# A change to a kernel

A Trainium2 kernel in raw Bass. Each change is traced through the code before it is run; then its result is given, and at the end why.

## The inputs

From the reference program:

~~~python
kernel_name = 'mk_lm_tower_d1_tok_ids2048_r4_fe0bb3'
~~~

The reference program's inputs, by name, type and shape:

~~~text
x: int32 [2, 1024]
L0_tok_hot_token_ids: int32 [8000]
L0_tok_hot_emb_w: float32 [8000, 512]
L0_tok_cold_emb_w: float32 [24000, 128]
L0_tok_proj_w: float32 [512, 128]
L0_attn_w_project: float32 [1536, 512]
L0_attn_w_out: float32 [512, 512]
L0_ffn_Wr: float32 [16, 512]
L0_ffn_bias: float32 [16]
L0_ffn_Wg: float32 [16, 512, 256]
L0_ffn_Wu: float32 [16, 512, 256]
L0_ffn_Wd: float32 [16, 256, 512]
L0_ffn_sWg: float32 [512, 256]
L0_ffn_sWu: float32 [512, 256]
L0_ffn_sWd: float32 [256, 512]
~~~

## The kernel

This version passes the check below. Parts that the changes do not touch are left out, as marked.

~~~python
from contextlib import ExitStack
import concourse.bass as bass
from concourse import mybir
F32 = mybir.dt.float32
F32R = mybir.dt.float32r
BF16 = mybir.dt.bfloat16
I32 = mybir.dt.int32
U32 = mybir.dt.uint32
ALU = mybir.AluOpType
ACT = mybir.ActivationFunctionType
AX = mybir.AxisListType
P = 128
VOCAB, NUM_HOT, NUM_COLD = 32000, 8000, 24000
BATCH, SEQ, D = 2, 1024, 512
T = BATCH * SEQ
NT = T // P
KC = D // P
LATENT = 128
HEADS, HD = 16, 32
GROUPS, GH = HEADS // 4, 4
ATT_SCALE = float(HD) ** -0.5
QT = SEQ // P
LN_EPS = 1e-5
E, TOPK, FF = 16, 2, 256
W_EPS = 1e-9
HI = VOCAB // 256
HOT_P, HOT_C = 125, 64
# ... lines 28 to 38 stand in the diff
class Chain:
    def __init__(self, eng, sem, start=0):
        self.eng, self.sem, self.n = eng, sem, start
    def __call__(self, ins):
        ins.then_inc(self.sem, 1)
        self.n = self.n + 1
        self.eng.wait_ge(self.sem, self.n)
def build(nc, a, out):
    ctx = ExitStack()
    with ctx:
        def sb(name, shape, dt=F32, where=ctx):
            return where.enter_context(nc.sbuf_tensor(name, shape, dt))
        def sem(name):
            return ctx.enter_context(nc.semaphore(name))
        ident = sb("ident", [P, P])
        ident_bf = sb("ident_bf", [P, P], BF16)
# ... lines 55 to 57 left out
        iota_bf = sb("iota_bf", [P, 256], BF16)
        half_neg = sb("half_neg", [P, 1])
        iota_e = sb("iota_e", [P, E])
        iota_p128 = sb("iota_p128", [P, T // P])
        iota_j = sb("iota_j", [P, TILES])
        iota_f = sb("iota_f", [P, P])
        tok_no1 = sb("tok_no1", [P, NT])
        upto_e = sb("upto_e", [P, E, E])
        psum = ctx.enter_context(nc.psum_tensor("psum", [P, 8, 512], F32))
        def bank(i, n=1):
            return psum[:, i:i + n, :].rearrange("p a n -> p (a n)")
        xn2_dram = nc.dram_tensor("xn2_scratch", [T, D], F32, kind="Internal").ap()
        h_dram = nc.dram_tensor("h_scratch", [T, D], F32, kind="Internal").ap()
        xnT = sb("xnT", [P, KC, T])
        tok_ctx = ExitStack()
        tk = lambda name, shape, dt=F32: sb(name, shape, dt, tok_ctx)
        oh_hi = tk("oh_hi", [HOT_P, HOT_C, HI], BF16)
        oh_hi_row = tk("oh_hi_row", [HOT_P, HOT_C, HI], BF16)
        oh_lo = tk("oh_lo", [HOT_P, HOT_C, 256], BF16)
        row_over_chunk = tk("row_over_chunk", [HOT_P, HOT_C])
        hot_ids = tk("hot_ids", [HOT_P, HOT_C], I32)
        tok_ids = tk("tok_ids", [P, NT], I32)
        hot_f = tk("hot_f", [HOT_P, HOT_C])
        hot_wrap = tk("hot_wrap", [HOT_P, HOT_C])
        hot_hi = tk("hot_hi", [HOT_P, HOT_C])
        hot_lo = tk("hot_lo", [HOT_P, HOT_C])
        hot_i = tk("hot_i", [HOT_P, 2, HOT_C], I32)
        row64 = tk("row64", [HOT_P, 1])
        chunk1 = tk("chunk1", [HOT_P, HOT_C])
        tok_f = tk("tok_f", [P, NT])
        tok_wrap = tk("tok_wrap", [P, NT])
        tok_i = tk("tok_i", [P, 3, NT], I32)
        tok_hi = tk("tok_hi", [P, NT])
        tok_lo = tk("tok_lo", [P, NT])
        seen = tk("seen", [HI, 256])
        seen_n = tk("seen_n", [HI, 1])
        seen_b = tk("seen_b", [HI, 1], BF16)
        rank_i = tk("rank_i", [HI, 3, 256], I32)
        tab_a = tk("tab_a", [HI, 512], BF16)
        tab_b = tk("tab_b", [HI, 256], BF16)
        tab_c = tk("tab_c", [HI, 1], BF16)
        tok_oh = tk("tok_oh", [P, NT, HI], BF16)
        tok_ohT = tk("tok_ohT", [HI, NT, P], BF16)
        prod = tk("prod", [P, 2, 2, 256])
        below = tk("below", [P, NT])
        hot_no = tk("hot_no", [P, NT])
        tmp_a = tk("tmp_a", [P, NT])
        tmp_b = tk("tmp_b", [P, NT])
        hot_row = tk("hot_row", [P, NT], I32)
        cold_row = tk("cold_row", [P, NT], I32)
        projT = tk("projT", [LATENT, D])
        tk("stack_room", [P, HOT_C * 256 - HOT_C * 2], BF16)
        hot_all = tk("hot_all", [P, NT, D])
        cold_all = tk("cold_all", [P, NT, LATENT])
        hot_vec = [hot_all[:, i, :] for i in range(NT)]
        cold_lat = [cold_all[:, i, :] for i in range(NT)]
        cold_T = tk("cold_T", [P, 2, P])
        stats = tk("stats", [P, 2, 6])
        mv = tk("mv", [P, 2, 2])
        rstd = tk("rstd", [P, 2])
        xn = tk("xn", [P, 2, D])
        tok_ctx.close()
        attnT = sb("attnT", [P, GROUPS * T])
        att_ctx = ExitStack()
        ak = lambda name, shape, dt=F32: sb(name, shape, dt, att_ctx)
        w_unit = ak("w_unit", [P, KC, 3 * P])
        full = ak("full", [P, 2, 512])
        part_hi = ak("part_hi", [P, 2, SEQ], F32R)
        part_lo = ak("part_lo", [P, 2, SEQ], F32R)
        q_stack, k_stack, v_unit = [], [], []
        for b in range(BATCH):
            v_unit.append(ak(f"v_unit{b}", [P, QT, P]))
# ... lines 130 to 250 left out
        s_w = sem("unit_weights_loaded")
        s_fill = sem("projection_ready")
        s_fact = sem("projection_copied_by_act")
        s_fdve = sem("projection_copied_by_dve")
        s_hi = sem("high_parts_ready")
        s_lo = sem("low_parts_ready")
        s_stack = [sem(f"stacks_loaded{b}") for b in range(BATCH)]
        s_S = sem("scores_ready")
        s_M = sem("row_max_ready")
        s_E = sem("probs_ready")
        s_T = sem("probs_turned")
        s_Ca = sem("probsT_copied_by_act")
        s_Cd = sem("probsT_copied_by_dve")
        s_Zr = sem("z_reciprocal_ready")
        s_Z = sem("z_inverse_ready")
        s_PV = sem("heads_summed")
        s_ZR = sem("z_rows_ready")
        s_AT = sem("attnT_ready")
# ... lines 269 to 289 left out
        s_looked = sem("lookup_reduced")
# ... lines 291 to 295 left out
        s_cvec = sem("cold_projected")
        s_h = sem("h_ready")
        s_hst = sem("h_stored")
# ... lines 299 to 302 left out
        s_xC = sem("xnT_ready")
        block = ctx.enter_context(nc.Block())
        BATCHES = 4
        PER = NT // BATCHES
        HEAD = 16
        STACKED = 16 * 8 * GH
        STEPS = QT * GH
        FILLS = 6
# ... lines 311 to 317 left out
        def bank_no(i, h, k):
            return banks.index((i, h, k))
        def copies(e, upto):
            return sum(copier(*x) == e for x in banks[:upto])
        def wait_bank_free(pe, u, n):
            m = n - 2
            x = banks[m % UB]
            v = u if m >= 0 else u - 1
            e = copier(*x)
            pe.wait_ge(s_Ca if e == "act" else s_Cd, HEAD + v * UCOPY[e] + copies(e, m % UB + 1))
        def load_w(sp, g):
            sp.dma_start(w_unit[:, :, :], a["wqkv"][g] if isinstance(g, int) else
                         a["wqkv"][bass.ds(g, 1), :, :, :].rearrange("o p k n -> (o p) k n")).then_inc(s_w, 16)
        def stack(sp, u, b, sides=(0, 1), first=False):
            if not first:
# ... lines 333 to 339 stand in the diff
                    for h in range(GH):
                        sp.dma_start(st[32 * r:32 * r + 32, h, :].bitcast(F32),
                                     src[32 * h:32 * h + 32, side, :].bitcast(F32)).then_inc(s_stack[b], 16)
        def att_sp(sp):
            def group(g, last):
                stack(sp, 2 * g + 1, 1)
                if not last:
                    sp.wait_ge(s_fill, HEAD + 2 * FILLS * (g + 1))
                    load_w(sp, g + 1)
                    stack(sp, 2 * g + 2, 0)
# ... lines 350 to 355 stand in the diff
            c = slice(half * 512, half * 512 + 512)
            pool.wait_ge(s_fact if side == 0 else s_fdve, HEAD + 3 * u + half + 1)
            if loaded is not None:
                pool.wait_ge(s_stack[1 - b], loaded)
            passed(pool)
            pool.tensor_copy(part_hi[:, side, c], full[:, side, :]).then_inc(s_hi, 1)
            pool.wait_ge(s_hi, HEAD + 4 * u + 2 * side + half + 1)
            pool.tensor_tensor(part_lo[:, side, c], full[:, side, :],
                               part_hi[:, side, c].bitcast(F32), ALU.subtract).then_inc(s_lo, 1)
        def att_pool(pool):
            def split(u, b, loaded):
                for side in range(2):
                    for half in range(2):
                        split_part(pool, u, b, side, half, loaded)
            def group(g, last):
# ... lines 371 to 376 left out
        def fill_evac(eng, who, u, f, b):
            src = bank(7)
            n = HEAD + FILLS * u + f + 1
            if f in (0, 1) and who == "act":
                eng.wait_ge(s_fill, n)
                eng.wait_ge(s_lo, HEAD + 4 * u + (f if f else -2))
                eng.activation(full[:, 0, :], src, ACT.Copy, scale=-ATT_SCALE).then_inc(s_fact, 1)
            if f in (2, 3) and who == "dve":
                eng.wait_ge(s_fill, n)
                eng.wait_ge(s_lo, HEAD + 4 * u + (3 if f == 3 else 0))
                eng.tensor_copy(full[:, 1, :], src).then_inc(s_fdve, 1)
            if f in (4, 5) and who == ("act", "dve")[f - 4]:
                eng.wait_ge(s_fill, n)
                eng.wait_ge(s_PV, HEAD + (u - 1) * QT)
                dst = v_unit[b][:, 4 * (f - 4):4 * (f - 4) + 4, :].rearrange("p a n -> p (a n)")
                if who == "act":
# ... lines 393 to 403 stand in the diff
                mm = pe.matmul(bank(7), w_unit[:, k, side * P:(side + 1) * P], xnT[:, k, t0:t0 + 512],
                               start=(k == 0), stop=(k == KC - 1), skip_group_check=True)
            else:
                t0 = b * SEQ + ((f - 4) * 4 + k) * P
                for c in range(KC):
                    mm = pe.matmul(bank(7)[:, k * P:(k + 1) * P], xnT[:, c, t0:t0 + P],
                                   w_unit[:, c, 2 * P:3 * P], start=(c == 0), stop=(c == KC - 1))
            if k == KC - 1:
                mm.then_inc(s_fill, 1)
        def att_pe(pe):
            def scores(u, b, n):
                i, h = n // GH, n % GH
                pe.wait_ge(s_E, HEAD + u * STEPS + n - 1)
                dst = bank(2 * (n % 2), 2)
                qs = q_stack[b][:, h, i * P:(i + 1) * P]
# ... lines 419 to 422 left out
            def turn(u, n):
                i, h = n // GH, n % GH
                pe.wait_ge(s_E, HEAD + u * STEPS + n + 1)
# ... lines 426 to 432 left out
            def heads(u, b, i):
                last = bank_no(i, GH - 1, turned_banks(i) - 1) + 1
                for e, s in (("act", s_Ca), ("dve", s_Cd)):
                    pe.wait_ge(s, HEAD + u * UCOPY[e] + copies(e, last))
                pe.wait_ge(s_AT, HEAD + u * QT + i)
                for j in range(i + 1):
                    for h in range(GH):
                        pe.matmul(bank(6)[32 * h:32 * h + 32, 0:P], v_unit[b][:, j, 32 * h:32 * h + 32],
                                  probsT[i % 2][:, h, j * P:(j + 1) * P], start=(j == 0), stop=(j == i))
                pe.wait_ge(s_Z, HEAD + u * QT + i + 1)
                pe.transpose(bank(6)[:, P:2 * P], z_inv[:, i % 2, :, :].rearrange("p h d -> p (h d)"),
                             ident[:, :]).then_inc(s_PV, 1)
            def unit(u, b, g, prev, nxt):
                for n in range(STEPS):
                    if n + 1 < STEPS:
                        scores(u, b, n + 1)
                    elif nxt:
# ... lines 450 to 452 left out
                    elif prev:
                        turn(u - 1, STEPS - 1)
                    if nxt and 0 <= (n - 2) // 5 < FILLS and (n - 2) % 5 < KC:
                        fill_piece(pe, u + 1, 1 - b, (n - 2) // 5, (n - 2) % 5, 16 * (g + 1 + b))
                    if n % GH == 2:
                        if n > GH:
                            heads(u, b, n // GH - 1)
                        elif prev:
                            heads(u - 1, 1 - b, QT - 1)
            def first_scores(u, b, g):
                pe.wait_ge(s_stack[b], STACKED * (g + 1))
                pe.wait_ge(s_fact, HEAD + 3 * u + 3)
                pe.wait_ge(s_fdve, HEAD + 3 * u + 3)
# ... lines 466 to 475 left out
        def copy_turned(eng, who, u, n):
            i, h = n // GH, n % GH
            for k in range(turned_banks(i)):
# ... lines 479 to 485 left out
                if who == "act":
                    eng.copy(dst, src).then_inc(s_Ca, 1)
                else:
                    eng.tensor_copy(dst, src).then_inc(s_Cd, 1)
        def att_act(act):
            def exp(u, n):
                i, h = n // GH, n % GH
                act.wait_ge(s_M, HEAD + u * STEPS + n + 1)
# ... lines 494 to 498 left out
                act.wait_ge(s_Z, HEAD + u * QT + i - 1)
                act.activation(probs[n % PSLOTS][:, 0:(i + 1) * P], bank(2 * (n % 2), 2)[:, 0:(i + 1) * P], ACT.Exp,
                               bias=nmax[:, n % 4:n % 4 + 1], scale=-1.0,
                               accum_out=z_sum[:, i % 2, h:h + 1]).then_inc(s_E, 1)
            def z_row(u, i):
                act.wait_ge(s_PV, HEAD + u * QT + i + 1)
                act.wait_ge(s_AT, HEAD + u * QT + i - 1)
                act.copy(z_rows[:, i % 2, :], bank(6)[:, P:2 * P]).then_inc(s_ZR, 1)
            def unit(u, b, prev, nxt):
                for n in range(STEPS):
                    if n >= 2:
                        copy_turned(act, "act", u, n - 2)
                    elif prev:
                        copy_turned(act, "act", u - 1, STEPS + n - 2)
                    exp(u, n)
                    if nxt and (n - 2) % 5 == 4 % 5 and 0 <= (n - 2) // 5 - 0 < FILLS:
                        fill_evac(act, "act", u + 1, (n - 2) // 5 - 0, 1 - b)
                    if n % GH == 3:
                        if n > GH:
                            z_row(u, n // GH - 1)
                        elif prev:
# ... lines 520 to 529 left out
        def att_dve(dve):
            def row_max(u, n):
                i = n // GH
                dve.wait_ge(s_S, HEAD + u * STEPS + n + 1)
                dve.wait_ge(s_E, HEAD + u * STEPS + n - 3)
                dve.sem_inc(s_dpassed, 1)
                row = bank(2 * (n % 2), 2)[:, 0:(i + 1) * P]
                dve.tensor_tensor_reduce(out=row, in0=row, in1=mask_row[:, (QT - 1 - i) * P:QT * P], scale=1.0,
                                         scalar=3.0e38, op0=ALU.add, op1=ALU.min,
                                         accum_out=nmax[:, n % 4:n % 4 + 1]).then_inc(s_M, 1)
            def z_invert(u, i):
                dve.wait_ge(s_E, HEAD + u * STEPS + GH * i + GH)
                dve.wait_ge(s_PV, HEAD + u * QT + i - 1)
                dve.reciprocal(z_rec[:, i % 2, :], z_sum[:, i % 2, :]).then_inc(s_Zr, 1)
                dve.wait_ge(s_Zr, HEAD + u * QT + i + 1)
                dve.tensor_copy(z_inv[:, i % 2, :, :],
                                z_rec[:, i % 2, :].unsqueeze(2).to_broadcast([P, GH, HD])).then_inc(s_Z, 1)
            def normalize(u, b, i, g):
                dve.wait_ge(s_ZR, HEAD + u * QT + i + 1)
                dst = attnT[:, bass.ds(g * T + (b * SEQ + i * P), P)]
                dve.tensor_tensor(dst, bank(6)[:, 0:P], z_rows[:, i % 2, :], ALU.mult).then_inc(s_AT, 1)
            def unit(u, b, g, pg, nxt):
                for n in range(STEPS):
                    row_max(u, n)
                    if nxt and (n - 2) % 5 == 4 % 5 and 0 <= (n - 2) // 5 - 0 < FILLS:
                        fill_evac(dve, "dve", u + 1, (n - 2) // 5 - 0, 1 - b)
                    if n >= 2:
                        copy_turned(dve, "dve", u, n - 2)
                    elif pg is not None:
                        copy_turned(dve, "dve", u - 1, STEPS + n - 2)
                    if n % GH == 0:
                        if n:
                            z_invert(u, n // GH - 1)
                        elif pg is not None:
                            z_invert(u - 1, QT - 1)
                    if n % GH == 3:
                        if n > GH:
                            normalize(u, b, n // GH - 1, g)
                        elif pg is not None:
# ... lines 569 to 587 left out
        SHARED = NT
# ... lines 589 to 591 left out
        def moe_sp(sp):
            units = 2 * GROUPS
            sp.wait_ge(s_hst, 16 * NT)
            sp.wait_ge(s_fill, HEAD + FILLS * units)
            sp.wait_ge(s_stack[1], STACKED * GROUPS)
            sp.wait_ge(s_fact, HEAD + FILLS // 2 * units)
            sp.wait_ge(s_fdve, HEAD + FILLS // 2 * units)
# ... lines 599 to 607 left out
            sp.wait_ge(s_AT, ATT_DONE)
# ... lines 609 to 618 left out
            def ready(m, s):
                sp.wait_ge(s_wl[s], 32 * (m + 1))
                sp.sem_inc(s_wr, 1)
# ... lines 622 to 642 left out
        def moe_pool(pool):
            pool.wait_ge(s_wo, 16)
            for k in range(KC):
                pool.tensor_copy(wo_hi[:, k, :], wo[:, k, :]).then_inc(s_wohi, 1)
                pool.wait_ge(s_wohi, k + 1)
                pool.tensor_tensor(wo_lo[:, k, :], wo[:, k, :], wo_hi[:, k, :].bitcast(F32),
                                   ALU.subtract).then_inc(s_wolo, 1)
            def split_weights(c):
                w = (KC + 2) * D // NT
                part = lambda x: x.rearrange("p k n -> p (k n)")[:, c * w:(c + 1) * w]
                if c == 0:
                    pool.wait_ge(s_sw, 32)
                pool.tensor_copy(part(ws_hi[:, :, :]), part(ws_full[:, 0:KC + 2, :])).then_inc(s_wshi, 1)
                pool.wait_ge(s_wshi, c + 1)
                pool.tensor_tensor(part(ws_lo[:, :, :]), part(ws_full[:, 0:KC + 2, :]),
                                   part(ws_hi[:, :, :]).bitcast(F32), ALU.subtract).then_inc(s_wslo, 1)
            def split_rows(c):
# ... lines 660 to 668 left out
                pool.tensor_tensor(lo, src, hi.bitcast(F32), ALU.subtract).then_inc(s_xslo, 1)
# ... lines 670 to 713 left out
        def moe_act(act):
            def router_exp(q):
                r = slice(q * (NT // 2), (q + 1) * (NT // 2))
                act.wait_ge(s_shift, q + 1)
                act.activation(probs_e[:, r, :], logits[:, r, :], ACT.Exp).then_inc(s_exp, 1)
            def attention_high(c):
                if c >= 2:
                    act.wait_ge(s_op, c - 1)
                act.copy(at_hi[:, c % 2, :].rearrange("p (g n) -> p g n", g=GROUPS),
                         attn_tile(c)).then_inc(s_athi, 1)
            act.wait_ge(s_AT, ATT_DONE)
            for c in range(4):
                attention_high(c)
            for c in range(NT):
                act.wait_ge(s_x2T, c + 1)
                act.copy(xnT[:, :, c * P:(c + 1) * P],
# ... lines 730 to 740 left out
            def turn_copy(n, p):
# ... lines 742 to 744 left out
                act.copy(gated_T[:, p, :], bank(4 + p)[:, 0:FF]).then_inc(s_gC, 1)
            def turn_high(n):
# ... lines 747 to 749 left out
                act.copy(gs_hi[:, n % 2, :], bank(4 + n % 2)[:, 0:FF]).then_inc(s_gshi, 1)
# ... lines 751 to 754 left out
            def routed(m, s, first, added):
                n = SHARED + 2 * m + s
                q = 1 - s
                if first:
# ... lines 759 to 762 left out
                if not first:
                    y_scale(n - 1, q, added)
            def y_scale(n, q, added):
# ... lines 766 to 768 left out
                act.activation(y_sb[:, q, :], bank(6 + q), ACT.Copy,
                               scale=slot_w[:, bass.ds(n - SHARED, 1)]).then_inc(s_yc, 1)
# ... lines 771 to 780 left out
        def moe_dve(dve):
# ... lines 782 to 790 left out
            def norm2(c):
# ... lines 792 to 796 left out
                dve.tensor_scalar(xn2[:, s, :], acc[:, c, :], mv2[:, s, 0:1], rstd2[:, s:s + 1],
                                  ALU.subtract, ALU.mult).then_inc(s_xn2, 1)
# ... lines 799 to 805 left out
            def half_tiles(q):
                return slice(q * (NT // 2), (q + 1) * (NT // 2))
            def router_shift(q):
# ... lines 809 to 811 left out
                dve.tensor_tensor(logits[:, r, :], logits[:, r, :], over_e(row_red[:, r], NT // 2),
                                  ALU.subtract).then_inc(s_shift, 1)
            def router_probs(q):
# ... lines 815 to 818 left out
                step(dve.tensor_tensor(probs_e[:, r, :], probs_e[:, r, :], over_e(row_red[:, r], NT // 2), ALU.mult))
# ... lines 820 to 823 left out
            def attention_low(c):
                dve.wait_ge(s_athi, c + 1)
                if c == 0:
                    dve.wait_ge(s_AT, ATT_DONE)
# ... lines 828 to 830 left out
                dve.tensor_tensor(four[0], attn_tile(c), four[1].bitcast(F32), ALU.subtract).then_inc(s_atlo, 1)
# ... lines 832 to 847 left out
            def weights():
# ... lines 849 to 851 left out
                step(dve.tensor_tensor(w_top[:, :, :], top_v[:, :, 0:TOPK],
                                       w_sum[:, :].unsqueeze(2).to_broadcast([P, NT, TOPK]), ALU.mult))
# ... lines 854 to 858 left out
            def places():
# ... lines 860 to 866 left out
                step(dve.tensor_tensor(cmp_e[:, :, :], tiles_e[:, :].unsqueeze(1).to_broadcast(ee),
                                       upto_e[:, :, :], ALU.mult))
                step(dve.tensor_reduce(tiles_to[:, :], cmp_e[:, :, :], AX.X, ALU.add))
                step(dve.tensor_tensor(base_e[:, :], tiles_to[:, :], tiles_e[:, :], ALU.subtract))
                step(dve.tensor_scalar(base_e[:, :], base_e[:, :], float(P), None, ALU.mult))
                dve.tensor_copy(tiles_to_i[:, :], tiles_to[:, :]).then_inc(s_plan, 1)
            def choice_places():
# ... lines 874 to 876 left out
                for k in range(TOPK):
                    step(dve.tensor_tensor(pos_pick[:, :, :], oh_e[:, k, :, :], pos_all[:, :, :], ALU.mult))
# ... lines 879 to 889 left out
            def slot_onehots(n0, n1):
                for n in range(n0, n1):
# ... lines 892 to 896 left out
                    dve.tensor_scalar(slot_hi[:, r, 0, :], iota_j[:, :], pos_hlf[:, 0, k, c:c + 1],
                                      tok_no1[:, c:c + 1], ALU.is_equal, ALU.mult).then_inc(s_slot, 1)
                    dve.tensor_scalar(slot_hi[:, r, 1, :], iota_j[:, :], pos_hlf[:, 0, k, c:c + 1],
                                      w_top[:, c, k:k + 1], ALU.is_equal, ALU.mult).then_inc(s_slot, 1)
            def slot_tokens():
# ... lines 902 to 906 left out
                step(dve.tensor_scalar(slot_pad[:, :], slot_f[:, :], 0.0, pad_row[:, :], ALU.is_lt, ALU.mult))
                dve.tensor_tensor(slot_out[:, :], slot_pad[:, :], slot_f[:, :], ALU.add).then_inc(s_plan, 1)
            def gate(n, p):
# ... lines 910 to 912 left out
                dve.tensor_tensor(gated[:, p, :], silu_g[:, p, :], bank(2 + p)[:, FF:2 * FF],
                                  ALU.mult).then_inc(s_gated, 1)
            def turn_low(n):
                dve.wait_ge(s_gshi, n + 1)
                dve.tensor_tensor(gs_lo[:, n % 2, :], bank(4 + n % 2)[:, 0:FF], gs_hi[:, n % 2, :].bitcast(F32),
                                  ALU.subtract).then_inc(s_gC, 1)
# ... lines 919 to 946 left out
            def row_copy(m, s, first):
                dve.wait_ge(s_xT2, 2 * m + (s + 1))
                if not first:
# ... lines 950 to 965 left out
        def moe_pe(pe):
# ... lines 967 to 979 left out
            pe.wait_ge(s_AT, ATT_DONE)
# ... lines 981 to 1070 left out
            def turn_rows(m, s, first):
                pe.wait_ge(s_xg[s], 16 * (m + 1))
                if not first:
# ... lines 1074 to 1077 left out
            def routed(m, s, before, after):
                n = SHARED + 2 * m + s
                e = pe.value_load(tile_e_i[0:1, bass.ds(2 * m + s, 1)], min_val=0, max_val=E - 1)
                half = pe.snap(e % WRING)
# ... lines 1082 to 1085 left out
                rhs = lambda k: w_gu[:, bass.ds(half, 1), k, :].rearrange("p o n -> p (o n)")
# ... lines 1087 to 1098 left out
            def down_of(n, p, j, half):
# ... lines 1100 to 1104 left out
                for k in range(2):
                    mm = pe.matmul(bank(6 + p), gated_T[:, p, k * P:(k + 1) * P],
                                   w_dn[:, bass.ds(half, 1), k, :].rearrange("p o n -> p (o n)"), start=(k == 0),
# ... lines 1108 to 1119 left out
            turn_gated(SHARED + LAST, 0)
            down_of(SHARED + LAST, 0, LAST, expert_half(LAST))
        @block.sync
        def _(sp):
            sp.dma_start(hot_ids[:, :], a["hot_ids"]).then_inc(s_in, 16)
            sp.dma_start(tok_ids[:, :], a["tok_ids"]).then_inc(s_tok, 16)
            sp.dma_start(projT[:, :], a["projT"]).then_inc(s_proj, 16)
            sp.wait_ge(s_zeros, 1)
            per = NT // ZERO_PARTS
            for k in range(ZERO_PARTS):
                sp.dma_start(hot_all[:, k * per:(k + 1) * per, :],
                             xn[:, 0, :].unsqueeze(1).to_broadcast([P, per, D])).then_inc(s_zero, 16)
            sp.dma_start(cold_all[:, :, :],
                         xn[:, 0, 0:LATENT].unsqueeze(1).to_broadcast([P, NT, LATENT])).then_inc(s_zero, 16)
            sp.wait_ge(s_table, 1)
            load_w(sp, 0)
# ... lines 1136 to 1150 stand in the diff
            pool.memset(ones_bf[:, :], 1.0).then_inc(s_const, 1)
            pool.memset(half_neg[:, :], -0.5).then_inc(s_const, 1)
            pool.iota(iota_bf[:, :], pattern=[[1, 256]], base=0, channel_multiplier=0,
                      allow_small_or_imprecise_dtypes=True).then_inc(s_const, 1)
            pool.iota(row64[:, :], pattern=[[0, 1]], base=0, channel_multiplier=HOT_C,
                      allow_small_or_imprecise_dtypes=True).then_inc(s_const, 1)
            pool.iota(chunk1[:, :], pattern=[[1, HOT_C]], base=1, channel_multiplier=0,
                      allow_small_or_imprecise_dtypes=True).then_inc(s_const, 1)
            for m, pattern, base, rows in (
                    (iota_e, [[1, E]], 0, 0), (iota_p128, [[P, T // P]], 0, 0), (iota_j, [[1, TILES]], 0, 0),
                    (iota_f, [[1, P]], 0, 0), (tok_no1, [[P, NT]], 1, 1)):
                pool.iota(m[:, :], pattern=pattern, base=base, channel_multiplier=rows,
                          allow_small_or_imprecise_dtypes=True).then_inc(s_moec, 1)
            pool.memset(upto_e[:, :, :], 1.0).then_inc(s_moec, 1)
            pool.wait_ge(s_moec, 6)
            pool.affine_select(out=upto_e[:, :, :], in_=upto_e[:, :, :], compare_op=ALU.is_ge, fill=0.0, base=0,
# ... lines 1167 to 1172 left out
                               pattern=[[1, P]], channel_multiplier=-1).then_inc(s_const, 1)
            own = mask_row[:, (QT - 1) * P:QT * P]
            pool.affine_select(out=own, in_=own, compare_op=ALU.is_ge, fill=1e9, base=0,
                               pattern=[[-1, P]], channel_multiplier=1).then_inc(s_const, 1)
            pool.wait_ge(s_zero, 16 * (ZERO_PARTS + 1))
            for c in range(NT):
                pool.wait_ge(s_rows, c // PER + 1)
                pool.indirect_dma_start(
                    out=cold_lat[c][:, :], out_offset=None, in_=a["cold_emb"],
                    in_offset=bass.IndirectOffsetOnAxis(ap=cold_row[:, c:c + 1], axis=0),
                    bounds_check=NUM_COLD - 1, oob_is_err=False).then_inc(s_coldg[c], 16)
                pool.indirect_dma_start(
                    out=hot_vec[c][:, :], out_offset=None, in_=a["hot_emb"],
                    in_offset=bass.IndirectOffsetOnAxis(ap=hot_row[:, c:c + 1], axis=0),
                    bounds_check=NUM_HOT - 1, oob_is_err=False).then_inc(s_hotg[c], 16)
                if c >= LAG + 1:
# ... lines 1189 to 1203 stand in the diff
                act.wait_ge(s_ohhi, c + 1)
                act.activation(oh_hi_row[:, c, :], oh_hi[:, c, :], ACT.Copy,
                               scale=row_over_chunk[:, c:c + 1]).then_inc(s_row, 1)
            for k in range(2):
                act.wait_ge(s_tohT, k + 1)
                act.copy(tok_ohT[:, 8 * k:8 * k + 8, :].rearrange("p a n -> p (a n)"),
                         bank(2 + k).bitcast(BF16)[0:HI, :]).then_inc(s_tohC, 1)
            for c in range(NT + 3):
                if c < NT:
                    act.wait_ge(s_coldT, c + 1)
                    if c >= 2:
                        act.wait_ge(s_cvec, c - 1)
                    act.copy(cold_T[:, c % 2, :], bank(6 if c % 2 else 0)[:, 0:P]).then_inc(s_coldC, 1)
                if c >= 3:
                    t = c - 3
# ... lines 1219 to 1232 stand in the diff
            dve.tensor_scalar(row_over_chunk[:, :], row_over_chunk[:, :], row64[:, :], None,
                              ALU.mult).then_inc(s_ratio, 1)
            dve.wait_ge(s_in, 16)
            def split_ids(raw, f, wrap, ints, hi, lo, clamp):
                step(dve.tensor_copy(f[:, :], raw[:, :]))
                step(dve.tensor_scalar(wrap[:, :], f[:, :], 0.0, float(VOCAB), ALU.is_lt, ALU.mult))
                step(dve.tensor_tensor(f[:, :], f[:, :], wrap[:, :], ALU.add))
                if clamp:
                    step(dve.tensor_scalar(f[:, :], f[:, :], 0.0, float(VOCAB - 1), ALU.max, ALU.min))
                step(dve.tensor_copy(ints[:, 0, :], f[:, :]))
                step(dve.tensor_scalar(ints[:, 1, :], ints[:, 0, :], 255, None, ALU.bitwise_and))
                step(dve.tensor_copy(lo[:, :], ints[:, 1, :]))
                step(dve.tensor_scalar(ints[:, 0, :], ints[:, 0, :], 8, None, ALU.arith_shift_right))
                step(dve.tensor_copy(hi[:, :], ints[:, 0, :]))
            split_ids(hot_ids, hot_f, hot_wrap, hot_i, hot_hi, hot_lo, False)
            for c in range(HOT_C):
                dve.tensor_scalar(oh_hi[:, c, :], iota_bf[0:HOT_P, 0:HI], hot_hi[:, c:c + 1], float(c + 1),
                                  ALU.is_equal, ALU.mult).then_inc(s_ohhi, 1)
# ... lines 1251 to 1260 left out
            step(dve.tensor_scalar(seen[:, :], tb[0:HI, 0:256], 1.0, None, ALU.min))
            step(dve.tensor_reduce(seen_n[:, :], seen[:, :], AX.X, ALU.add))
            dve.tensor_copy(seen_b[:, :], seen_n[:, :]).then_inc(s_seen, 1)
            step(dve.tensor_scalar(tab_a[:, 256:512], tb[0:HI, 256:512], float(HOT_C * (HOT_P - 1)), None, ALU.min))
            step(dve.tensor_scalar(tab_b[:, :], tb[0:HI, 0:256], float(HOT_C), None, ALU.min))
            dve.wait_ge(s_base, 1)
            step(dve.tensor_copy(rank_i[:, 0, 0:1], bank(1)[0:HI, 0:1]))
            step(dve.tensor_scalar(rank_i[:, 1, 0:1], rank_i[:, 0, 0:1], 127, None, ALU.bitwise_and))
            step(dve.tensor_scalar(rank_i[:, 2, 0:1], rank_i[:, 0, 0:1], ~127, None, ALU.bitwise_and))
            step(dve.tensor_copy(tab_c[:, :], rank_i[:, 2, 0:1]))
            step(dve.tensor_tensor(seen[:, 0:1], seen[:, 0:1], rank_i[:, 1, 0:1], ALU.add))
            dve.tensor_copy(tab_a[:, 0:256], seen[:, :]).then_inc(s_tab, 1)
            def look_up(c):
                s = c % 2
                if c >= 2:
                    dve.wait_ge(s_looked, 2 * (c - 1))
# ... lines 1277 to 1283 stand in the diff
                dve.wait_ge(s_looked, 2 * (k + 1) * PER)
                step(dve.tensor_scalar(tmp_a[:, r], hot_no[:, r], 0.0, SKIP, ALU.is_equal, ALU.mult))
                step(dve.tensor_tensor(tmp_a[:, r], tmp_a[:, r], hot_no[:, r], ALU.add))
                dve.tensor_scalar(hot_row[:, r], tmp_a[:, r], -1.0, None, ALU.add).then_inc(s_dve, 1)
                step.n += 1
                step(dve.tensor_tensor(tmp_b[:, r], tok_f[:, r], below[:, r], ALU.subtract))
                step(dve.tensor_scalar(tmp_b[:, r], tmp_b[:, r], 0.0, float(NUM_COLD - 1), ALU.max, ALU.min))
                step(dve.tensor_scalar(tmp_a[:, r], hot_no[:, r], 0.0, SKIP, ALU.is_gt, ALU.mult))
                dve.tensor_tensor(cold_row[:, r], tmp_a[:, r], tmp_b[:, r], ALU.add).then_inc(s_rows, 1)
            def embed(c):
                s = c % 2
                dve.wait_ge(s_cvec, c + 1)
                dve.wait_ge(s_hotg[c], 16)
                hv = hot_vec[c]
                dve.tensor_tensor(hv[:, :], hv[:, :], bank(5 if s else 1), ALU.add).then_inc(s_h, 1)
                dve.wait_ge(s_h, c + 1)
                step(dve.bn_stats(stats[:, s, :], hv[:, :]))
                step(dve.bn_aggr(mv[:, s, :], stats[:, s, :]))
                dve.tensor_scalar(mv[:, s, 1:2], mv[:, s, 1:2], LN_EPS, None, ALU.add).then_inc(s_var, 1)
            def norm(c):
                s = c % 2
                dve.wait_ge(s_rstd, c + 1)
                if c >= 2:
# ... lines 1307 to 1323 stand in the diff
        def _(pe):
            for s in (s_S, s_T, s_fill, s_PV):
                pe.sem_inc(s, HEAD)
            pe.wait_ge(s_const, 9)
            for c in range(HOT_C):
                pe.wait_ge(s_ohlo, c + 1)
                pe.matmul(bank(0)[0:HI, 0:256], oh_hi[:, c, :], oh_lo[:, c, :],
                          start=(c == 0), stop=(c == HOT_C - 1), skip_group_check=True)
                pe.wait_ge(s_row, c + 1)
                mm = pe.matmul(bank(0)[0:HI, 256:512], oh_hi_row[:, c, :], oh_lo[:, c, :],
                               start=False, stop=(c == HOT_C - 1), skip_group_check=True)
            mm.then_inc(s_table, 1)
            for k in range(2):
                pe.wait_ge(s_toh, 8 * k + 8)
                for c in range(8):
                    mm = pe.transpose(bank(2 + k).bitcast(BF16)[0:HI, c * P:(c + 1) * P], tok_oh[:, 8 * k + c, :],
                                      ident_bf[:, :])
                mm.then_inc(s_tohT, 1)
            pe.wait_ge(s_seen, 1)
            pe.matmul(bank(1)[0:HI, 0:1], tri_bf[0:HI, 0:HI], seen_b[:, :], start=True,
# ... lines 1344 to 1358 stand in the diff
                    pe.wait_ge(s_coldg[c], 16)
                    if c >= 2:
                        pe.wait_ge(s_coldC, c - 1)
                    pe.transpose(bank(6 if c % 2 else 0)[:, 0:P], cold_lat[c][:, :],
                                 ident[:, :]).then_inc(s_coldT, 1)
                if 1 <= c <= NT:
# ... lines 1365 to 1371 stand in the diff
                              stop=True).then_inc(s_cvec, 1)
                if c >= 3:
                    t = c - 3
                    pe.wait_ge(s_xn, t + 1)
                    if t >= 2:
                        pe.wait_ge(s_xC, t - 1)
                    for k in range(KC):
# ... lines 1379 to 1388 stand in the diff
def layouts(f):
    import numpy as np
    c = np.ascontiguousarray
    def gate_up(wg, wu):
        return c(np.concatenate([wg, wu], -1).reshape(-1, KC, P, D).transpose(0, 2, 1, 3))
    def down(wd):
        return c(wd.reshape(-1, FF // P, P, D).transpose(0, 2, 1, 3))
    return {
        "tok_ids": c(f["x"].reshape(NT, P).T),
        "hot_ids": c(f["L0_tok_hot_token_ids"].reshape(HOT_P, HOT_C)),
        "hot_emb": c(f["L0_tok_hot_emb_w"]),
        "cold_emb": c(f["L0_tok_cold_emb_w"]),
        "projT": c(f["L0_tok_proj_w"].T),
        "wqkv": c(f["L0_attn_w_project"].reshape(3, GROUPS, P, KC, P).transpose(1, 4, 3, 0, 2)
                  .reshape(GROUPS, P, KC, 3 * P)),
# ... lines 1404 to 1411 left out
def kernel(**inputs):
# ... lines 1413 to 1423 left out
    return r.results[0]["out_0"][:T].reshape(BATCH, SEQ, D)
~~~

## The check

Each version is built for the chip and then run in the instruction-level simulator with its race detector on. The run must end, and the outputs must be finite and agree with the reference within bounds. A version can fail by a data race, a semaphore race, a deadlock, NaN or inf, wrong values, a read of memory that it has not written, or a refusal by the build. The simulator fills memory that was never written with NaN and refuses most reads of bytes that still belong to an earlier tile.

## Change 1, to the kernel above

~~~diff
--- before.py
+++ after.py
@@ -28,11 +28,12 @@
 SKIP = 100000.0
 TILES = TOPK * T // P + E - 1
 WRING = 4
-LAG = 4
+LAG = 1
+EARLY_LOOKS = 12
+FIRST_FILL = {7: 0, 8: 2, 9: 4, 11: 1, 12: 3, 13: 5}
 SPLIT0 = 5
 SLOT_RING = 6
 SLOT0 = 6
-FILL0 = NT // BATCH + 3
 PSLOTS = 2
 GATHER_AHEAD = 4
 ZERO_PARTS = 4
@@ -333,7 +334,7 @@
                 sp.wait_ge(s_S, HEAD + (u - 1) * STEPS)
             for side in sides:
                 st = (q_stack, k_stack)[side][b]
-                sp.wait_ge(s_lo, HEAD + 4 * u + 2 * side + 2)
+                sp.wait_ge(s_lo, HEAD + (3 + side if first else 4 * u + 2 * side + 2))
                 for r in range(4):
                     low = r % 2 if side == 0 else r // 2
                     src = part_lo if low else part_hi
@@ -350,6 +351,8 @@
             with sp.Fori(0, GROUPS - 1) as g:
                 group(g, False)
             group(GROUPS - 1, True)
+        def look_bank(c):
+            return bank(4 if c % 2 == 0 else 5 if c < EARLY_LOOKS else 7)
         def passed(pool):
             pool.sem_inc(s_passed, 1)
         def split_part(pool, u, b, side, half, loaded):
@@ -393,11 +396,54 @@
                     eng.copy(dst, src).then_inc(s_fact, 1)
                 else:
                     eng.tensor_copy(dst, src).then_inc(s_fdve, 1)
+        def first_high(act, c):
+            f = FIRST_FILL[c]
+            n = list(FIRST_FILL.values()).index(f)
+            side, half = f // 2, f % 2
+            cols = slice(half * 512, half * 512 + 512)
+            act.wait_ge(s_fill, HEAD + n + 1)
+            if side == 0:
+                act.activation(part_hi[:, 0, cols], bank(7), ACT.Copy, scale=-ATT_SCALE).then_inc(s_hi, 1)
+            elif side == 1:
+                act.copy(part_hi[:, 1, cols], bank(7)).then_inc(s_hi, 1)
+            elif half == 0:
+                act.copy(v_unit[0][:, 0:4, :].rearrange("p a n -> p (a n)"), bank(7)).then_inc(s_fact, 1)
+        def first_low(dve, c):
+            f = FIRST_FILL[c]
+            n = list(FIRST_FILL.values()).index(f)
+            side, half = f // 2, f % 2
+            cols = slice(half * 512, half * 512 + 512)
+            if side < 2:
+                dve.wait_ge(s_hi, HEAD + 2 * half + side + 1)
+                if side == 0:
+                    dve.scalar_tensor_tensor(out=part_lo[:, 0, cols], in0=bank(7), scalar=-ATT_SCALE,
+                                             in1=part_hi[:, 0, cols].bitcast(F32), op0=ALU.mult,
+                                             op1=ALU.subtract).then_inc(s_lo, 1)
+                else:
+                    dve.tensor_tensor(part_lo[:, 1, cols], bank(7), part_hi[:, 1, cols].bitcast(F32),
+                                      ALU.subtract).then_inc(s_lo, 1)
+            elif half == 1:
+                dve.wait_ge(s_fill, HEAD + n + 1)
+                dve.tensor_copy(v_unit[0][:, 4:8, :].rearrange("p a n -> p (a n)"), bank(7)).then_inc(s_fdve, 1)
+        def first_piece(pe, c):
+            f = FIRST_FILL[c]
+            pe.wait_ge(s_w, 16)
+            pe.wait_ge(s_xC, 4 * (f % 2) + 4)
+            if f == 0:
+                pe.wait_ge(s_looked, 2 * NT)
+            elif f == 1:
+                pe.wait_ge(s_fact, HEAD + 3)
+            else:
+                pe.wait_ge(s_lo, HEAD + {2: 1, 4: 2, 3: 3, 5: 4}[f])
+            for k in range(KC):
+                fill_products(pe, 0, f, k)
         def fill_piece(pe, u, b, f, k, loads):
             if k == 0:
                 pe.wait_ge(s_w, loads)
                 copied, count = ((s_fdve, 0), (s_fact, 1), (s_fact, 2), (s_fdve, 1), (s_fdve, 2), (s_fact, 3))[f]
                 pe.wait_ge(copied, HEAD + 3 * u + count)
+            fill_products(pe, b, f, k)
+        def fill_products(pe, b, f, k):
             if f < 4:
                 side, half = f // 2, f % 2
                 t0 = b * SEQ + half * 512
@@ -1136,15 +1182,12 @@
             for c in range(NT):
                 sp.wait_ge(s_h, c + 1)
                 sp.dma_start(h_dram[c * P:(c + 1) * P, :], hot_vec[c][:, :]).then_inc(s_hst, 16)
-                if c == NT - LAG:
+                if c == NT - 4:
                     stack(sp, 0, 0, (0,), first=True)
-            stack(sp, 0, 0, (1,), first=True)
             att_sp(sp)
             moe_sp(sp)
         @block.gpsimd
         def _(pool):
-            for s in (s_lo, s_hi):
-                pool.sem_inc(s, HEAD)
             pool.memset(xn[:, 0, :], 0.0).then_inc(s_zeros, 1)
             for m, v in ((ident, 0.0), (ident_bf, 0.0), (tri_bf, 1.0), (mask_row, 0.0)):
                 pool.memset(m[:, :], v).then_inc(s_pool, 1)
@@ -1189,15 +1232,13 @@
                     inv_std(pool, c - LAG - 1)
             for c in range(NT - LAG - 1, NT):
                 inv_std(pool, c)
-                if c < NT - 1:
-                    half = c - NT + LAG + 1
-                    split_part(pool, 0, 0, half // 2, half % 2, None)
             att_pool(pool)
             moe_pool(pool)
         @block.scalar
         def _(act):
-            for s in (s_E, s_Ca, s_fact, s_ZR):
+            for s in (s_E, s_Ca, s_fact, s_ZR, s_hi):
                 act.sem_inc(s, HEAD)
+            act.sem_inc(s_fact, 2)
             act.wait_ge(s_const, 9)
             act.wait_ge(s_ratio, 1)
             for c in range(HOT_C):
@@ -1219,14 +1260,17 @@
                     act.wait_ge(s_xT, t + 1)
                     act.copy(xnT[:, :, t * P:(t + 1) * P],
                              bank(2 + t % 2).rearrange("p (k n) -> p k n", k=KC)).then_inc(s_xC, 1)
-                if 0 <= c - FILL0 < FILLS:
-                    fill_evac(act, "act", 0, c - FILL0, 0)
+                if c in FIRST_FILL:
+                    first_high(act, c)
+                if c == 14:
+                    stack(act, 0, 0, (1,), first=True)
             att_act(act)
             moe_act(act)
         @block.vector
         def _(dve):
-            for s in (s_M, s_Cd, s_Zr, s_Z, s_AT, s_fdve):
+            for s in (s_M, s_Cd, s_Zr, s_Z, s_AT, s_fdve, s_lo):
                 dve.sem_inc(s, HEAD)
+            dve.sem_inc(s_fdve, 2)
             step = Chain(dve, s_dve)
             dve.wait_ge(s_const, 5)
             step(dve.reciprocal(row_over_chunk[:, :], chunk1[:, :]))
@@ -1277,7 +1321,7 @@
                 dve.wait_ge(s_look, c + 1)
                 for part, test, total in ((0, ALU.is_le, below), (1, ALU.is_equal, hot_no)):
                     dve.scalar_tensor_tensor(out=prod[:, s, part, :], in0=iota_bf[:, :], scalar=tok_lo[:, c:c + 1],
-                                             in1=bank(4 + s)[:, 256 * part:256 * part + 256], op0=test,
+                                             in1=look_bank(c)[:, 256 * part:256 * part + 256], op0=test,
                                              op1=ALU.mult, accum_out=total[:, c:c + 1]).then_inc(s_looked, 1)
             def row_numbers(k):
                 r = slice(k * PER, (k + 1) * PER)
@@ -1307,17 +1351,21 @@
                     dve.wait_ge(s_xT, c - 1)
                 dve.tensor_scalar(xn[:, s, :], hot_vec[c][:, :], mv[:, s, 0:1], rstd[:, s:s + 1],
                                   ALU.subtract, ALU.mult).then_inc(s_xn, 1)
-            for k in range(BATCHES):
+            for k in range(EARLY_LOOKS // PER):
                 for c in range(k * PER, (k + 1) * PER):
                     look_up(c)
                 row_numbers(k)
             for c in range(NT + 1):
+                if c - 1 in FIRST_FILL:
+                    first_low(dve, c - 1)
                 if c < NT:
                     embed(c)
                 if c >= 1:
                     norm(c - 1)
-                if 0 <= c + 1 - FILL0 < FILLS:
-                    fill_evac(dve, "dve", 0, c + 1 - FILL0, 0)
+                if 1 <= c <= NT - EARLY_LOOKS:
+                    look_up(EARLY_LOOKS + c - 1)
+                if c == NT - EARLY_LOOKS:
+                    row_numbers(BATCHES - 1)
             att_dve(dve)
             moe_dve(dve)
         @block.tensor
@@ -1344,15 +1392,17 @@
                       stop=True).then_inc(s_base, 1)
             pe.wait_ge(s_tab, 1)
             pe.wait_ge(s_tohC, 2)
-            for c in range(NT):
+            def look(c):
                 if c >= 2:
                     pe.wait_ge(s_looked, 2 * (c - 1))
-                b = bank(4 + c % 2)
+                b = look_bank(c)
                 oh = tok_ohT[:, c, :]
                 pe.matmul(b, oh, tab_a[:, :], start=True, stop=False, skip_group_check=True)
                 pe.matmul(b[:, 256:512], oh, tab_b[:, :], start=False, stop=False, skip_group_check=True)
                 pe.matmul(b[:, 0:1], oh, tab_c[:, :], start=False, stop=True,
                           skip_group_check=True).then_inc(s_look, 1)
+            for c in range(EARLY_LOOKS):
+                look(c)
             pe.wait_ge(s_proj, 16)
             for c in range(NT + 3):
                 if c < NT:
@@ -1365,7 +1415,7 @@
                     t = c - 1
                     pe.wait_ge(s_coldC, t + 1)
                     if t == 1:
-                        pe.wait_ge(s_looked, 2 * NT)
+                        pe.wait_ge(s_looked, 2 * EARLY_LOOKS)
                     if t >= 2:
                         pe.wait_ge(s_h, t - 1)
                     pe.matmul(bank(5 if t % 2 else 1), cold_T[:, t % 2, :], projT[:, :], start=True,
@@ -1379,10 +1429,10 @@
                         mm = pe.transpose(bank(2 + t % 2)[:, k * P:(k + 1) * P], xn[:, t % 2, k * P:(k + 1) * P],
                                           ident[:, :])
                     mm.then_inc(s_xT, 1)
-                if 0 <= c - FILL0 < FILLS:
-                    pe.wait_ge(s_xC, NT // BATCH)
-                    for k in range(KC):
-                        fill_piece(pe, 0, 0, c - FILL0, k, 16)
+                if 1 <= c <= NT - EARLY_LOOKS:
+                    look(EARLY_LOOKS + c - 1)
+                if c in FIRST_FILL:
+                    first_piece(pe, c)
             pe.wait_ge(s_xC, NT)
             att_pe(pe)
             moe_pe(pe)
~~~

### Trace

1. The hunks in order.
 - Constants: `LAG` 4→1, `EARLY_LOOKS = 12`, `FIRST_FILL` added, `FILL0` removed.
 - `stack`: the first wait is now `HEAD + 3 + side` on `s_lo`.
 - `look_bank`: PSUM banks 4, 5, 7.
 - `first_high`, `first_low`, `first_piece`, `fill_products`: bank 7, `part_hi`, `part_lo`, `v_unit[0]`, `s_fill`, `s_hi`, `s_lo`, `s_fact`, `s_fdve`.
 - SP: side 0 of the first stack stays after c=12; side 1 leaves SP.
 - Pool: the HEAD increments and the four `split_part` calls go.
 - ACT: HEAD on `s_hi`, +2 on `s_fact`, first highs, side 1 stack at c=14.
 - DVE: HEAD on `s_lo`, +2 on `s_fdve`, first lows, late lookups 12..15.
 - PE: `look` split 12+4, the `s_looked` wait becomes 24, first pieces.

2. Do the unit-0 totals still match? `s_fact` starts at 16+2 and f4 adds one, giving HEAD+3. `s_fdve` starts at 16+2 and f5 adds one, giving HEAD+3. `s_hi` and `s_lo` gain four each, from f0, f2, f1, f3. `s_fill` gains six. Unit 1 expects exactly `HEAD + 3*u` and `HEAD + 4*u`, so the counts agree.

3. Is the order inside `s_hi` and `s_lo` right? `first_low` waits for `HEAD + 2 * half + side + 1`: f0→1, f2→2, f1→3, f3→4, the order of ACT at c=7, 8, 11, 12. Side 0 of the stack needs f0 and f1, which is lo 3; side 1 needs f3, which is lo 4. `3 + side` gives exactly those, and each low follows its high.

4. Bank 7 between fills. f2 waits for lo 1, f4 for lo 2, f1 for `s_fact` HEAD+3 (the ACT copy of f4), f3 for lo 3, f5 for lo 4. Each is the last reader of the previous fill. Unit 1's f0 waits for `s_fdve` HEAD+3, the copy of f5. DVE reads bank 7 only after `s_hi`, so ACT and DVE do not collide there.

5. Bank 7 against lookups. Lookups 13 and 15 use it; f0 waits `pe.wait_ge(s_looked, 2 * NT)`, i.e. all 32. Lookup 15 waits for 28, so 13 has been read. Even lookups stay in bank 4, with 12 waiting for 22, past lookup 10. Bank 5 passes to the projection of t=1 after `2 * EARLY_LOOKS` = 24, which covers the early odd lookups. No conflict appears.

6. Can the interleaved lookups block? PE c=3 runs look 14, needing 26, which DVE makes at c=1 after `embed(1)` (projection 2, issued at PE c=2). PE c=4 runs look 15, needing 28 from DVE c=2, whose `embed(2)` needs the projection of PE c=3. `row_numbers(3)` runs at DVE c=4; Pool needs that `s_rows` 4 only for gather 12. Before it Pool has run `inv_std` 0..9, and DVE c=4 needs only `inv_std(3)`, from Pool c=5. The chain moves.

7. LAG=1. Pool at c=2 calls `inv_std(0)`, at c=15 `inv_std(13)`, and the tail is 14 and 15: all sixteen. `norm(k-1)` at DVE k needs Pool c=k+1, whose gather needs nothing from that norm, apart from the row batches in step 6. No cycle there.

8. Late fills. PE c=7 needs `s_xC` 4, made by ACT at c=6. f2 at PE c=8 needs lo 1, the start of DVE iteration 8; iteration 7 needs projection 8, issued earlier in PE c=8. At c=11, `s_xC` 8 comes from ACT c=10 and the f4 copy from ACT c=9. f5 at c=13 needs lo 4, from DVE iteration 13, whose predecessor needs projection 13, issued earlier in PE c=13. ACT's wait for lo 4 at c=14 resolves for the same reason. A deadlock is not found.

9. Operands. f0 and f1 on DVE compute `-ATT_SCALE * bank - part_hi` from one PSUM and one SBUF input; the Trainium skill's PSUM page allows at most one PSUM tensor input to VectorE. `part_hi` is written from PSUM by ACT as `F32R`, with the scale that unit 1 uses. The values match the old split. ACT may issue a plain DMA through its hardware descriptor path, per the skill's DMA page.

10. Two queues on `s_stack[0]`: 16 transfers from SP and 16 from ACT, 512 in all, equal to `STACKED`. `first_scores` waits for the full 512, so a partial count cannot pass. Later additions for u=2 follow the scores of unit 0.

11. Removed `split_part` calls also removed four `passed(pool)` increments of `s_passed`. Does a wait count them? No printed line waits on `s_passed`; it resembles `s_dpassed`, also only incremented in the printed lines. Lines are left out, so this stays open.

12. Overlaid memory. `attnT` takes bytes 0..32768 of the released region, `w_unit` to 38912, `full` to 43008, `part_hi` to 51200, `part_lo` to 59392, `v_unit0` to 63488, if the buffers are laid end to end. The one-hot tables cover 0..64768 and are last read before `s_table`. `w_unit` is loaded after `sp.wait_ge(s_table, 1)`, and the first pieces follow that load by `s_w`. These writes are ordered.

13. The side 1 stack lost the implicit `s_h` 16 of SP's loop. ACT at c=14 has waited for lo 4 and `s_coldT` 15, while projections of t=14 and 15 still read `projT` and the gather for c=15 may still read `cold_row`. Does `k_stack[0]` lie on them? `projT` sits near 85.8..87.9 KB (decimal) of the region. With q0 and k0 placed directly after `v_unit0`, k0 would span 79872..96256 and race; with both v units and both q stacks first, it would lie inside `stack_room`, about 87.9..120.4 KB. The allocating lines are left out, so no race is established.

14. Side 0 goes after `s_h` 13 as before; its late readers (those of `tok_ohT` among them) finish by DVE c=4, so the postponed lookups do not reach it.

15. Weighing: semaphore counts, bank reuse, lookup order and fill order all close on printed lines. The riskiest new access is the `k_stack[0]` write by ACT at c=14. Its sources are closed by `s_lo` HEAD+4, but its destination's earlier owner depends on unseen lines. No fault follows from printed code, so the forecast is a pass, with a data race as the main alternative and an unseen wait on `s_passed` behind it.

Verdict before the run: it passes the check (chance of passing: 60 in 100).

### Result

The version failed with a data race.

~~~text
RaceCondition: Single-core race (core 0)
WRITE(k_stack0) without proper synchronization with prior op READ(projT) which is PE instruction #320, but this WRITE is only synchronized with PE instructions through #318. The current op is SDMA packets on HWDGE queue of Activation (qActDynamicHW) engines 0,1,2,3,4,5,6,7,8,9,10,11,12,13,14,15 (#1 on engine 0).
Prior Instruction I-6709 :  PE Matmult wait:S[h_ready]>=13 out=[dt.float32@psum_set+512:[[4096, 128], [1, 512]]] in=[dt.float32@projT_set:[[512, 128], [1, 512]], dt.float32@cold_T_set:[[256, 128], [1, 128]]] start_tensor_calc=True stop_tensor_calc=True tile_size=(128, 128) tile_position=(0, 0)  update:S[cold_projected]++1
Current Instruction I-1798 : ACT DMACopy out=[dt.float32@k_stack0_set+1024:[[4096, 32], [1, 1024]]] in=[dt.float32@part_hi_set+66560:[[2048, 32], [1, 1024]]] queue=qActDynamicHW mode=Copy oob_is_err=True cce_op=AluOpType.bypass single_packet=False ant_dge_precooked=False  update:S[stacks_loaded0]+=16
~~~

## Trying a fix

Step 13 found this. The PE matmul #320, waiting `h_ready` 13, is the `t = 14` projection reading `projT`; ACT's `k_stack0` copy at `c == 14` is ordered only through PE #318. The repair can restore SP's dropped `s_h` 16, after ACT's `s_coldC` 16 to avoid deadlock.

~~~diff
--- before.py
+++ after.py
@@ -1263,5 +1263,6 @@
                 if c in FIRST_FILL:
                     first_high(act, c)
-                if c == 14:
+                if c == NT:
+                    act.wait_ge(s_h, NT)
                     stack(act, 0, 0, (1,), first=True)
             att_act(act)
~~~

`s_h` 16 comes from `embed(15)`, which waits for `s_cvec` 16 and `s_hotg[15]`, so the last `projT` read and hot gather precede the copy; ACT's `s_coldT` 16 covers the cold gather. At `c == NT` ACT has issued `s_coldC` 16, and `embed(15)` needs nothing later from ACT, so no cycle appears. The 512 count stays. The main risk is a left-out wait on `s_passed`, or another overlay that this race hid. Chance of passing: 83 in 100.

The patched version failed with a data race.

~~~text
RaceCondition: Single-core race (core 0)
WRITE(probsT0) without proper synchronization with prior op READ(hot_all) that updates h_stored to 224, but this WRITE only waited on h_stored >= 208. The prior op is SDMA packets on HWDGE queue of SP (qSPDynamicHW) engines 0,1,2,3,4,5,6,7,8,9,10,11,12,13,14,15 (#38 on engine 0).
Prior Instruction I-107 :  SP DMACopy wait:S[h_ready]>=14 out=[dt.float32@h_scratch_set+851968:[[512, 128], [1, 512]]] in=[dt.float32@hot_all_set+6656:[[8192, 128], [1, 512]]] queue=qSPDynamicHW mode=Copy oob_is_err=True cce_op=AluOpType.bypass single_packet=False ant_dge_precooked=True  update:S[h_stored]+=16
Current Instruction I-1849 : ACT TensorCopy wait:S[heads_summed]>=15 out=[dt.float32@probsT0_set+1792:[[3584, 128], [1, 128]]] in=[dt.float32@psum_set+2048:[[4096, 128], [1, 128]]]  update:S[probsT_copied_by_act]++1
~~~

### A second try, on top of the first

The first fault is gone; another that it hid now shows. SP DMA #38 is the store of tile 13: it starts at `hot_all` 6656 = 13 * 512, waits `s_h` 14 and raises `s_hst` to 224. ACT's unit-0 write into overlaid `probsT0`, waiting `s_PV` 15, is ordered only through 208, 13 stores. Those precede SP's side 0 stack on its rings. Before the change the side 1 stack also followed stores 13 to 15 there, and a later packet's write follows an earlier packet's read on one ring, so `s_stack[0]` 512 covered them. Moving side 1 to ACT at `c == 14` lost that; `s_h` 16 does not show the stores finished. A repair must order all stores before the side 1 stack, whose count gates every score.

~~~diff
--- before.py
+++ after.py
@@ -1265,4 +1265,5 @@
                 if c == NT:
                     act.wait_ge(s_h, NT)
+                    act.wait_ge(s_hst, 16 * NT)
                     stack(act, 0, 0, (1,), first=True)
             att_act(act)
~~~

`s_hst` 256 counts all 16 stores in full. ACT's stack then follows them, and `first_scores` waits for `s_stack[0]` 512, so ACT and DVE attention writes, and the Pool splits before `k_stack1`, inherit the order. The last stores need `embed(15)` and SP past `s_lo` HEAD+3, neither of which needs ACT beyond `c == NT`, so no cycle appears. The stack count is unchanged. An unseen wait on `s_passed` or another overlay remains possible. Chance of passing: 84 in 100.

The patched version passed the check.

The passing run confirms that the two waits clear both reported races; the patched version was not run on a chip. The patch cures the fault. The `s_h` wait is redundant, since the last store is issued after `s_h` 16. It gives up the side 1 stack's place at `c == 14`: the stack and ACT's last `xnT` copies now follow all stores. The second try's "must" is too strong: the second message asks only that the stores come before the attention writes, and an `s_hst` wait on PE before the first scores would be another place to order them. The forecast's Pool wait before `k_stack1` guesses at `loaded` in left-out lines.

## Why change 1 failed

Freed bytes may be rewritten only after every late read and write of their earlier owner, and a DMA that changes queue loses both the waits and the ring order of its old place. `tok_ctx.close()` frees `projT` and `hot_all`. The messages show `k_stack0` over `projT` and `probsT0` over `hot_all`; that `k_stack0` takes exactly bytes 79872..96256 is likely. Store order on one ring does not carry to ACT's queue. A chip could be harmed: engines are ordered only through semaphores, per the Trainium skill's architecture page, so projection 14 may multiply by K data (not run).

The trace in hindsight. Step 13 had the first fault in hand, then closed with "no race is established" because another order of the buffers would fall in `stack_room`. The printed `q_stack, k_stack, v_unit = [], [], []` followed by `for b in range(BATCH):` makes per-batch allocation the more natural reading, so step 15 wrongly put the pass above the race.

Its suspicion about the last gather and `cold_row` is likely also real under that layout, and `hot_row` is exposed in the same way (neither reported by a run). The patched version's waits cover both.

No step weighed the stores of `hot_all`. Step 10 looked at the two queues on `s_stack[0]` but counted transfers only; it did not ask what SP's ring order had given the count of 512.

Step 11's open question on `s_passed` did no damage: the patched version keeps that removal. Step 4's clause that DVE reads bank 7 only after `s_hi` is not true of f5, whose copy waits on `s_fill`, nor of lookups 13 and 15; ACT does not read the bank at those points, so its conclusion stands.

To carry over. When a DMA into memory freed from an earlier phase moves to another queue or an earlier point, list the waits and the ring order its old place implied, and check each late reader of the overlaid bytes, stores included, against the new ones. If the more natural allocation order gives an overlap with a late access that the new waits do not order, forecast the race.
